# A change to a kernel

A Trainium2 kernel in raw Bass. Each change is traced through the code before it is run; then its result is given, and at the end why.

## The inputs

From the reference program:

~~~python
kernel_name = 'mk_cond_seq_d2_seqx_r8_2f1e09'
~~~

The reference program's inputs, by name, type and shape:

~~~text
x: float32 [16, 128, 128]
cond_1024: float32 [16, 128]
mask_BxS_bf0: bool [16, 128]
mask_BxSxSx11_ik0: int32 [16, 128, 128, 11]
L0_cond_w_adaln1: float32 [256, 128]
L0_cond_b_adaln1: float32 [256]
L0_cond_w_adaln2: float32 [256, 128]
L0_cond_b_adaln2: float32 [256]
L0_cond_wq: float32 [128, 128]
L0_cond_bq: float32 [128]
L0_cond_wk: float32 [128, 128]
L0_cond_bk: float32 [128]
L0_cond_wv: float32 [128, 128]
L0_cond_bv: float32 [128]
L0_cond_wo: float32 [128, 128]
L0_cond_bo: float32 [128]
L0_cond_w1: float32 [512, 128]
L0_cond_b1: float32 [512]
L0_cond_w2: float32 [128, 512]
L0_cond_b2: float32 [128]
L1_cond_W_self: float32 [128, 256]
L1_cond_b_self: float32 [128]
L1_cond_w_bias: float32 [11]
L1_cond_b_bias: float32 []
L1_cond_Wq: float32 [2, 128, 128]
L1_cond_bq: float32 [2, 128]
L1_cond_Wk: float32 [2, 128, 128]
L1_cond_bk: float32 [2, 128]
L1_cond_Wout: float32 [2, 16, 8, 128]
L1_cond_bout: float32 [2, 128]
~~~

## The kernel

This version passes the check below. Parts that the changes do not touch are left out, as marked.

~~~python
from contextlib import ExitStack
import numpy as np
import concourse.bass as bass
from concourse import mybir
ALU = mybir.AluOpType
ACT = mybir.ActivationFunctionType
AX = mybir.AxisListType
F32 = mybir.dt.float32
BF16 = mybir.dt.bfloat16
I32 = mybir.dt.int32
U8 = mybir.dt.uint8
P = 128
B = 16
NH = 16
HD = 8
MC = 4
GB = 4
NG = B // GB
GT = GB * P
M = 20
L = 11
HC = 6
CHUNK_HEAD = (0, 6, 10)
CHUNK_NEW = (0, 0, 2)
ROWS = HC * M
QK_SCALE = float(1.0 / np.sqrt(HD))
EPS = 1e-5
NEG = -9000000000000000.0
MASKED = -1e30
# ... lines 30 to 36 left out
W_NAMES = (("wq", P), ("wk", P), ("wv", P), ("wa1", 2 * P), ("cond", B), ("wa2", 2 * P), ("ws", 2 * P),
           ("wo", P), ("w1", MC * P), ("w2", MC * P), ("gq", 2 * P), ("gk", 2 * P), ("gout", 6 * HC * HD))
# ... lines 39 to 45 left out
V_NAMES = (("bq", 1), ("bk", 1), ("bv", 1), ("bo", 0), ("ba1", 2), ("ba2", 2), ("bself", 1), ("b1", MC),
           ("b2", 1), ("gbq", 2), ("gbk", 2), ("gbout", 2))
# ... lines 48 to 52 left out
V_COLS = _n
def build(nc, x, wall, vecs, bo_row, edge_w, mask_cols, mask_row, adj, out):
    with ExitStack() as ctx:
        def sb(name, shape, dt=F32):
            return ctx.enter_context(nc.sbuf_tensor(name, shape, dt))
        def sem(name):
            return ctx.enter_context(nc.semaphore(name))
        psum = ctx.enter_context(nc.psum_tensor("psum", [P, 8, 512], F32))
        w = sb("w", [P, W_COLS])
        vec = sb("vec", [P, V_COLS])
        bo_all = sb("bo_all", [P, P])
        edge_all = sb("edge_all", [P, L + 1])
        mask_c = sb("mask_c", [P, B], U8)
        mask_r = sb("mask_r", [1, B * P], U8)
        mask_neg = sb("mask_neg", [1, B * P], BF16)
        keep = sb("keep", [P, B])
# ... lines 69 to 71 left out
        head_mask = sb("head_mask", [P, NH])
        chunk_mask = sb("chunk_mask", [ROWS, HC * HD])
        batch_mask = sb("batch_mask", [B, B * P])
        ones_bf = batch_mask[0:3, 0:NH * P // 2].bitcast(BF16)
# ... lines 76 to 82 stand in the diff
        v_mem = sb("v_mem", [P, B * NH * (HD + 1)])
        v_aug = v_mem[:].rearrange("p (b h d) -> p b h d", b=B, h=NH)
        parts = sb("parts", [P, 3, 2, B * P], BF16)
        attn_all = sb("attn_all", [P, B, P])
        sfT_all = v_mem[:, 0:B * P]
# ... lines 88 to 92 left out
        norm_mem = sb("norm_mem", [P, 2 * GT])
        split_mem = sb("split_mem", [P, 4 * GT])
        xn = norm_mem[:, 0:GT].rearrange("p (b d) -> p b d", b=GB)
        nT = norm_mem[:, GT:2 * GT]
        qk32 = split_mem[:, 0:2 * GT].rearrange("p (s t) -> p s t", s=2)
        rest = split_mem[:, 2 * GT:4 * GT].rearrange("p (s t) -> p s t", s=2)
        SIDE = 2 * NH * GT
# ... lines 100 to 110 left out
        v_fixed = sb("v_fixed", [P, GB, NH, HD + 1])
        o_rows = norm_mem[:].rearrange("p (j t) -> p j t", j=2)
        den_inv = sb("den_inv", [P, NH])
        attn_g, x_bo, x1, xn2 = (split_mem[:, n * GT:(n + 1) * GT].rearrange("p (b d) -> p b d", b=GB)
                                 for n in range(4))
        attnT = norm_mem[:, 0:GT]
        n2T = norm_mem[:, GT:2 * GT]
        x1T_all = late_mem[:, 0:B * P]
        feat_all = late_mem[:, B * P:3 * B * P].rearrange("p (a t) -> p a t", a=2)
        hT = probs_mem[:].rearrange("p (c t) -> p c t", c=MC)
        nonzero = sb("nonzero", [B, GT])
        adj_int = sb("adj_int", [P, B * M * L], I32)
        adj_f = sb("adj_f", [P, B * M * L])
        edge_bias = sb("edge_bias", [P, 2, B * M])
        edge_sum = sb("edge_sum", [P, 2, B * M])
        edge_keep = sb("edge_keep", [P, 2, B * M])
        HM = NH * M
# ... lines 128 to 136 left out
        gkT = graph_mem[:, at + GB * 2 * P:at + GB * 2 * (P + M)].rearrange("p (b d m) -> p b d m", b=GB, d=2)
        key_feat = split_mem[:, 0:GB * HC * M].rearrange("p (b h m) -> p b h m", b=GB, h=HC)
        aff_max = sb("aff_max", [P, 2, 2, NH])
        gwT = probs_mem[0:ROWS, 0:6 * P]
        v_blocks = sb("v_blocks", [ROWS, 2, 6, HC, HD + 1])
        gden_inv = sb("gden_inv", [P, 2 * NH])
        gout_d = probs_mem[:, 6 * P:10 * P].rearrange("p (b d f) -> p b d f", b=2, d=2)
# ... lines 144 to 150 stand in the diff
            keep_col split_hi split_r split_mid split_done
            s_ready max_done neg_zeroed neg_hi neg_r neg_mid neg_done neg_turned neg_copied st_ready exp_done pv_done
            o_zeroed o_copied o_turned den_done norm_done
# ... lines 154 to 160 stand in the diff
        s = {n: sem(n) for n in names}
        negmax_in = [sem(f"negmax_in{j}") for j in range(GB)]
        out_done = [sem(f"out_done{j}") for j in range(GB)]
        def W(name, n=P, at=0):
            return w[:, W_AT[name] + at:W_AT[name] + at + n]
        def V(name, n=1, at=0):
            return vec[:, V_AT[name] + at:V_AT[name] + at + n]
        def bank(k):
            return psum[:, k, :]
        def group(t, g):
            return t[:, bass.ts(g, GT)]
        def known(b):
            return isinstance(b, int)
        def reuse(eng, semaphore, value, b, first):
            if not known(b) or b >= first:
                eng.wait_ge(semaphore, value)
# ... lines 177 to 185 stand in the diff
                sp.dma_start(t[row:row + n].rearrange("r (a t) -> r a t", t=NH * P),
                             ones_bf[0:n].unsqueeze(1).to_broadcast([n, SIDE // (NH * P), NH * P])).then_inc(
                                 s["stack_ones_in"], 16)
            sp.wait_ge(s["mask_neg_made"], 1)
            def stack(g, turn):
                reuse(sp, s["stack_in"], 16 * N_STACK * g, g, 1)
                sp.wait_ge(s["split_done"], g + 1)
                reuse(sp, s["st_ready"], 4 * GB * (g - 1), g, 2)
                for buf, side, which in ((q_stack, 0, Q_PARTS), (k_stack, 1, K_PARTS)):
                    for n, part in enumerate(which):
                        sp.dma_start(buf[n * HD:(n + 1) * HD, turn].rearrange("r h j t -> r h (j t)"),
                                     parts[:, part, side, bass.ts(g, GT)]).then_inc(s["stack_in"], 16)
                sp.dma_start(k_stack[ROW_MASK:ROW_MASK + 1, turn].rearrange("r h j t -> r h (j t)"),
                             group(mask_neg, g).unsqueeze(1).to_broadcast([1, NH, GT])).then_inc(
# ... lines 200 to 202 left out
            with sp.Fori(1, NG // 2) as pair:
                stack(2 * pair, 0)
                stack(2 * pair + 1, 1)
            with sp.Fori(0, NG) as g:
                for j in range(GB):
                    b = GB * g + j
                    sp.wait_ge(s["y_done"], b + 1)
                    sp.dma_start(out[bass.ds(b, 1)].rearrange("b t d -> t b d"), y_all[:, bass.ds(b, 1), :]).then_inc(out_done[j], 16)
            for j in range(GB):
# ... lines 212 to 232 stand in the diff
            nc.gpsimd.memset(head_mask[:], 1.0).then_inc(s["head_mask_a"], 1)
            nc.gpsimd.memset(chunk_mask[:], 1.0).then_inc(s["chunk_mask_a"], 1)
            pool.wait_ge(s["stack_ones_in"], 16 * 2)
            nc.gpsimd.memset(batch_mask[:], 1.0).then_inc(s["batch_mask_a"], 1)
            nc.gpsimd.memset(ones_col[:], 1.0).then_inc(s["masks_made"], 1)
            def band(t, sem_a, width, pattern):
                pool.wait_ge(sem_a, 1)
                lo = [[-width * n if n else 0, c] for n, c in pattern]
                nc.gpsimd.affine_select(out=t, in_=t, compare_op=ALU.is_ge, fill=0.0, base=0,
                                        pattern=lo, channel_multiplier=1).then_inc(sem_a, 1)
                pool.wait_ge(sem_a, 2)
                hi = [[width * n if n else 0, c] for n, c in pattern]
                nc.gpsimd.affine_select(out=t, in_=t, compare_op=ALU.is_ge, fill=0.0, base=width - 1,
                                        pattern=hi, channel_multiplier=-1).then_inc(s["masks_made"], 1)
            band(head_mask[:], s["head_mask_a"], HD, [[1, NH]])
            band(chunk_mask[:].rearrange("p (h d) -> p h d", h=HC), s["chunk_mask_a"], M, [[1, HC], [0, HD]])
            band(batch_mask[:].rearrange("p (b t) -> p b t", b=B), s["batch_mask_a"], 1, [[1, B], [0, P]])
            pool.wait_ge(s["masks_made"], 5)
            for j in range(2):
                nc.gpsimd.tensor_copy(
# ... lines 253 to 281 stand in the diff
                mb = edge_bias[:, :, bass.ds(b * M, M)]
                for d in range(2):
                    nc.gpsimd.tensor_tensor(
                        aff_b[:, j % 2, d, :].rearrange("p (h m) -> p h m", h=NH), aff[:, j % 2, d, :].rearrange("p (h m) -> p h m", h=NH),
                        mb[:, d, :].unsqueeze(1).to_broadcast([P, NH, M]), ALU.add).then_inc(s["aff_biased"], 1)
            def centre(b, j):
                pool.wait_ge(s["aff_maxed"], b + 1)
                reuse(pool, s["gw_ready"], b - 1, b, 2)
                nc.gpsimd.tensor_tensor(
                    aff_c[:, j % 2].rearrange("p d (h m) -> p (d h) m", h=NH), aff_b[:, j % 2].rearrange("p d (h m) -> p (d h) m", h=NH),
                    aff_max[:, j % 2].rearrange("p d h -> p (d h)").unsqueeze(2).to_broadcast([P, 2 * NH, M]),
                    ALU.subtract).then_inc(s["aff_centred"], 1)
            def sum_directions(b, j):
                pool.wait_ge(s["gnorm_done"], b + 1)
                reuse(pool, s["gpre_done"], b - 1, b, 2)
                nc.gpsimd.tensor_tensor(gout_sum[:, j % 2], gout_d[:, j % 2, 0], gout_d[:, j % 2, 1], ALU.add).then_inc(s["gsum_done"], 1)
            def pool_step(g, j, n=None):
                b = GB * g + j
                if not known(g) or 1 <= b <= B:
                    add_bias(b - 1, (j - 1) % GB)
                if not known(g) or 4 <= b < B + 4:
                    sum_directions(b - 4, j)
                if not known(g) or 1 <= b <= B:
                    centre(b - 1, (j - 1) % GB)
            pool.wait_ge(s["edge_mb_done"], 1)
            for j in range(2 * GB):
                pool_step(j // GB, j % GB)
            with pool.Fori(2, NG) as g:
                for j in range(GB):
                    pool_step(g, j)
            for j in range(GB):
# ... lines 313 to 325 stand in the diff
                    nc.scalar.activation(nT[:, bass.ts(j, P)], psum[:, 0, bass.ts(j, P)], ACT.Identity,
                                         scale=ada[:, 0, bass.ds(g * GB + j, 1)],
                                         bias=ada[:, 1, bass.ds(g * GB + j, 1)]).then_inc(s["nT_ready"], 1)
                act.wait_ge(s["q_ready"], g + 1)
                reuse(act, s["split_r"], g, g, 1)
# ... lines 331 to 336 stand in the diff
            def fix_values(b, j):
                reuse(act, s["pv_done"], 4 * (b - GB) + 4, b, GB)
                act.wait_ge(s["v_done"], B)
                act.wait_ge(s["keep_col"], 1)
                nc.scalar.copy(v_fixed[:, j], v_aug[:, bass.ds(b, 1)].rearrange("p b h d -> p (b h) d")).then_inc(
# ... lines 342 to 347 left out
            def copy_negmax(g, j):
                b = GB * g + j
                act.wait_ge(s["neg_turned"], b + 1)
                if not known(g) or b >= 2:
# ... lines 352 to 354 left out
                act.dma_start(q_stack[ROW_NEGMAX:ROW_NEGMAX + 3, bass.ds(g & 1, 1), :, j, :].rearrange("r g h t -> r (g h) t"), neg_rows[:, j % 2, :]).then_inc(negmax_in[j], 16)
# ... lines 356 to 359 left out
            def act_step(g, j):
                b = GB * g + j
                if not known(g) or 2 <= b < B + 2:
                    exp(b - 2, 0)
                    exp(b - 2, 1)
                if not known(g) or 3 <= b < B + 3:
                    copy_values(b - 3, (j - 3) % GB)
                if not known(g) or 1 <= b <= B:
                    fix_values(b - 1, (j - 1) % GB)
                    copy_negmax(g - (j == 0), (j - 1) % GB)
                if not known(g) or 2 <= b < B + 2:
# ... lines 371 to 373 left out
                act_step(0, j)
            with act.Fori(1, NG) as g:
                for j in range(GB):
# ... lines 377 to 386 stand in the diff
                for j in range(GB):
                    nc.scalar.activation(n2T[:, bass.ts(j, P)], psum[:, 3, bass.ts(j, P)], ACT.Identity,
                                         scale=ada[:, 2, bass.ds(g * GB + j, 1)],
                                         bias=ada[:, 3, bass.ds(g * GB + j, 1)]).then_inc(s["n2T_ready"], 1)
            def gelu(g, c):
                act.wait_ge(s["h_ready"], MC * g + c + 1)
# ... lines 393 to 404 stand in the diff
                self_features(g)
            for c in range(MC):
                gelu(NG - 1, c)
            self_features(NG - 1)
            def queries_and_keys(b, j):
                act.wait_ge(s["gq_ready"], b + 1)
                reuse(act, s["aff_ready"], b - GB + 1, b, GB)
                for d in range(2):
                    nc.scalar.activation(gqT[:, j, d, :], bank(0)[:, d * P:(d + 1) * P], ACT.Identity, scale=QK_SCALE,
                                         bias=gbq_scaled[:, d:d + 1]).then_inc(s["gqT_done"], 1)
                for d in range(2):
                    nc.scalar.activation(gkT[:, j, d, :], bank(0)[:, 2 * P + d * M:2 * P + (d + 1) * M], ACT.Identity,
                                         bias=V("gbk", 1, d)).then_inc(s["gqT_done"], 1)
            def copies(b, j):
                reuse(act, s["fT_ready"], b - GB + 1, b, GB)
                nc.scalar.copy(feat[:, j], feat_all[:, :, bass.ts(b, P)]).then_inc(s["feat_copied"], 1)
                reuse(act, s["vb_ready"], b - GB + 1, b, GB)
                nc.scalar.copy(key_feat[:, j], sfT_all[:, bass.ds(b * P, M)].unsqueeze(1).to_broadcast([P, HC, M])
# ... lines 423 to 427 left out
            def graph_weights(b, j):
                act.wait_ge(s["gw_turned"], b + 1)
                reuse(act, s["gpv_ready"], b, b, 1)
                nc.scalar.copy(gwT.rearrange("p (d t) -> p d t", d=2),
                               psum[0:ROWS, 3:5, 0:3 * P]).then_inc(s["gwT_done"], 1)
            def graph_act_step(g, j):
                b = GB * g + j
                if not known(g) or 2 <= b < B + 2:
                    graph_exp(b - 2, (j - 2) % GB)
                if not known(g) or b < B:
# ... lines 438 to 448 stand in the diff
                for j in range(GB):
                    graph_act_step(g, j)
            for j in range(2 * GB):
# ... lines 452 to 464 stand in the diff
                dve.wait_ge(stats_sem, GB * g + GB)
                nc.vector.memset(carrier[:], 0.0)
                for j in range(GB):
                    nc.vector.bn_aggr(mean_var[:, j, :], stats[:, j, :]).then_inc(mv_sem, 1)
                dve.wait_ge(mv_sem, GB * g + GB)
                nc.vector.tensor_scalar(var_eps[:], mean_var[:, :, 1], EPS, None, ALU.add).then_inc(eps_sem, 1)
            def normalise(dst, src, ready_sem):
                for j in range(GB):
                    nc.vector.tensor_scalar(dst[:, j, :], src(j), mean_var[:, j, 0:1], rstd[:, j:j + 1],
                                            ALU.subtract, ALU.mult).then_inc(ready_sem, 1)
# ... lines 475 to 514 stand in the diff
                                        AX.X, ALU.max).then_inc(s["max_done"], 1)
            def split_negmax(b):
                dve.wait_ge(s["max_done"], 4 * b + 4)
                reuse(dve, s["neg_turned"], b, b, 1)
                nc.vector.tensor_scalar(neg_parts[:, 0, :], row_max[:], -1.0, None, ALU.mult).then_inc(s["neg_hi"], 1)
                dve.wait_ge(s["neg_hi"], b + 1)
                nc.vector.scalar_tensor_tensor(neg_rest[:], row_max[:], -1.0, neg_parts[:, 0, :], ALU.mult,
                                               ALU.subtract).then_inc(s["neg_r"], 1)
# ... lines 523 to 525 left out
                nc.vector.tensor_tensor(neg_parts[:, 2, :], neg_rest[:], neg_parts[:, 1, :], ALU.subtract).then_inc(
                    s["neg_done"], 1)
            def attn_normalise(b):
                dve.wait_ge(s["o_turned"], b + 1)
                o = bank(2).rearrange("p (h d) -> p h d", h=NH)
                nc.vector.reciprocal(den_inv[:], o[:, :, HD]).then_inc(s["den_done"], 1)
                dve.wait_ge(s["den_done"], b + 1)
# ... lines 533 to 546 stand in the diff
                    if not known(g) or b < B:
                        quad_max(b, c)
                    if c == 1 and (not known(g) or 4 <= b < B + 4):
# ... lines 550 to 574 stand in the diff
                reuse(dve, s["x1_turned"], g, g, 1)
                nc.vector.tensor_tensor(x1.rearrange("p b d -> p (b d)"), bank(1), x_bo.rearrange("p b d -> p (b d)"),
                                        ALU.add).then_inc(s["x1_ready"], 1)
                dve.wait_ge(s["x1_ready"], g + 1)
# ... lines 579 to 583 left out
                nc.vector.tensor_scalar(group(x1T_all, g), bank(2), V("b2"), None, ALU.add).then_inc(s["x1T_ready"], 1)
            def x2_and_rows(g):
                dve.wait_ge(s["y_ready"], g + 1)
                dve.wait_ge(s["x1T_ready"], g + 1)
                nc.vector.tensor_tensor(feat_all[:, 0, bass.ts(g, GT)], bank(6), group(x1T_all, g), ALU.add).then_inc(
                    s["x2T_ready"], 1)
# ... lines 590 to 605 stand in the diff
            def key_blocks(b, j):
                dve.wait_ge(s["gqT_done"], 4 * b + 4)
                reuse(dve, s["aff_ready"], b - GB + 1, b, GB)
                nc.vector.tensor_tensor(
                    k_blocks[:, j].rearrange("p d (h m) -> p d h m", h=NH),
                    gkT[:, j].unsqueeze(2).to_broadcast([P, 2, NH, M]),
                    head_mask[:].unsqueeze(1).unsqueeze(3).to_broadcast([P, 2, NH, M]), ALU.mult).then_inc(s["kblk_done"], 1)
            def mask_aff(b, j):
                dve.wait_ge(s["aff_ready"], b + 1)
                reuse(dve, s["aff_biased"], 2 * (b - 2) + 2, b, 2)
                nc.vector.tensor_tensor(
                    aff[:, j % 2].rearrange("p d (h m) -> p d h m", h=NH),
                    psum[:, 6:8, 0:NH * M].rearrange("p d (h m) -> p d h m", h=NH),
                    edge_keep[:, :, bass.ds(b * M, M)].unsqueeze(2).to_broadcast([P, 2, NH, M]), ALU.mult
                ).then_inc(s["aff_masked"], 1)
            def max_aff(b, j):
                dve.wait_ge(s["aff_biased"], 2 * b + 2)
                reuse(dve, s["aff_centred"], b - 1, b, 2)
                nc.vector.tensor_reduce(aff_max[:, j % 2].rearrange("p d h -> p (d h)"),
                                        aff_b[:, j % 2].rearrange("p d (h m) -> p (d h) m", h=NH), AX.X, ALU.max).then_inc(s["aff_maxed"], 1)
            def value_blocks(b, j):
                dve.wait_ge(s["vb_ready"], b + 1)
                reuse(dve, s["gpv_ready"], b - 1, b, 2)
                nc.vector.tensor_tensor(
                    v_blocks[:, j % 2, :, :, 0:HD], psum[0:ROWS, 2, 0:6 * HC * HD].rearrange("p (k h d) -> p k h d", k=6, h=HC),
                    chunk_mask[:].rearrange("p (h d) -> p h d", h=HC).unsqueeze(1).to_broadcast([ROWS, 6, HC, HD]), ALU.mult
                ).then_inc(s["vblk_done"], 1)
            def graph_normalise(b, j):
                dve.wait_ge(s["gpv_ready"], b + 1)
                o = bank(5)[:, 0:2 * NH * (HD + 1)].rearrange("p (h d) -> p h d", h=2 * NH)
                nc.vector.reciprocal(gden_inv[:], o[:, :, HD]).then_inc(s["gden_done"], 1)
                dve.wait_ge(s["gden_done"], b + 1)
                reuse(dve, s["gsum_done"], b - 1, b, 2)
                nc.vector.tensor_tensor(gout_d[:, j % 2].rearrange("p d (h e) -> p (d h) e", h=NH), o[:, :, 0:HD],
                                        gden_inv[:].unsqueeze(2).to_broadcast([P, 2 * NH, HD]), ALU.mult).then_inc(
                                            s["gnorm_done"], 1)
            def finish(b, j):
                dve.wait_ge(s["gsum_done"], b + 1)
                dve.wait_ge(s["fT_ready"], b + 1)
                nc.vector.tensor_tensor(g_pre[:], bank(1)[:, P:2 * P], gout_sum[:, j % 2], ALU.add).then_inc(s["gpre_done"], 1)
                dve.wait_ge(s["gpre_done"], b + 1)
                nc.vector.scalar_tensor_tensor(y_all[:, bass.ds(b, 1), :].rearrange("p b d -> p (b d)"), g_pre[:], 0.0, bank(1)[:, 0:P], ALU.max, ALU.add).then_inc(
                    s["y_done"], 1)
            def graph_dve_step(g, j):
                b = GB * g + j
                if not known(g) or 1 <= b <= B:
# ... lines 652 to 663 stand in the diff
            key_blocks(0, 0)
            for j in range(2 * GB):
                graph_dve_step(j // GB, j % GB)
            with dve.Fori(2, NG - 1) as g:
                for j in range(GB):
                    graph_dve_step(g, j)
            for j in range(2 * GB + 1):
                graph_dve_step(NG - 1 + j // GB, j % GB)
        @block.tensor
        def _(pe):
            def mm(dst, lhsT, rhs, start=True, stop=True):
                return nc.tensor.matmul(dst, lhsT, rhs, start=start, stop=stop)
            pe.wait_ge(s["w_loaded"], 16)
            for n in range(4):
                mm(bank(7)[:, n * B:(n + 1) * B], W(("wa1", "wa2")[n // 2], P, n % 2 * P), W("cond", B)).then_inc(s["ada_ready"], 1)
            mm(psum[0:B, 6, 0:P], W("cond", B), W("ws", P, P)).then_inc(s["qvec_ready"], 1)
            pe.wait_ge(s["ident_made"], 2)
            def project_in(g):
# ... lines 682 to 685 left out
                pe.wait_ge(s["nT_ready"], GB * g + GB)
# ... lines 687 to 689 left out
                reuse(pe, s["v_done"], GB * g, g, 1)
                for j in range(GB):
                    t = mm(bank(3)[:, j * P:(j + 1) * P], nT[:, j * P:(j + 1) * P], W("wv"))
                t.then_inc(s["v_ready"], 1)
            project_in(0)
            with pe.Fori(1, NG) as g:
                project_in(g)
            def stacked(t, rows, g, j, h, slot=None):
                return t[0:rows, bass.ds(g % 2 if rows == ROWS_ST else g & 1, 1), h, j, :].rearrange("r g t -> r (g t)")
# ... lines 699 to 752 left out
            pe.wait_ge(s["ident_bf_made"], 1)
# ... lines 754 to 761 left out
            pe.wait_ge(s["wrest_loaded"], 16)
            pe.wait_ge(s["norm_done"], B)
# ... lines 764 to 766 left out
            pe.wait_ge(s["masks_made"], 5 + 2)
            def turn_attn(g):
# ... lines 769 to 772 left out
                t.then_inc(s["attn_turned"], 1)
            def project(g):
                pe.wait_ge(s["attnT_ready"], g + 1)
# ... lines 776 to 778 left out
                t.then_inc(s["wo_ready"], 1)
# ... lines 780 to 797 left out
            def mlp_out(g):
                pe.wait_ge(s["bank6_read"], g + 1)
# ... lines 800 to 803 left out
            def self_features(g):
                pe.wait_ge(s["x2T_ready"], g + 1)
                mm(psum[0:B, 7, :], ones_col[:], feat_all[:, 0, bass.ts(g, GT)]).then_inc(s["rowsum_ready"], 1)
# ... lines 807 to 828 left out
            pe.wait_ge(s["attnT_ready"], NG)
            pe.wait_ge(s["x1_ready"], NG)
            pe.wait_ge(s["x1T_ready"], NG)
            pe.wait_ge(s["n2T_ready"], B)
            pe.wait_ge(s["gelu_ready"], MC * NG)
            pe.wait_ge(s["bank6_read"], NG + 1)
            pe.wait_ge(s["nonzero_ready"], NG)
            def queries_and_keys(b):
                reuse(pe, s["gqT_done"], 4 * b, b, 1)
                for d in range(2):
                    mm(bank(0)[:, d * P:(d + 1) * P], W("gq", P, d * P), sfT_all[:, bass.ts(b, P)])
                for d in range(2):
                    t = mm(bank(0)[:, 2 * P + d * M:2 * P + (d + 1) * M], W("gk", P, d * P), sfT_all[:, bass.ds(b * P, M)])
                t.then_inc(s["gq_ready"], 1)
            def turn_weights(b, j):
                pe.wait_ge(s["gw_ready"], b + 1)
                reuse(pe, s["gwT_done"], b, b, 1)
                for d in range(2):
                    for c in range(3):
                        h = CHUNK_HEAD[c]
                        t = nc.tensor.transpose(psum[0:ROWS, 3 + d, c * P:(c + 1) * P], gw[:, j % 2, d, h * M:h * M + ROWS], ident[:])
                t.then_inc(s["gw_turned"], 1)
            def graph_values(b, j):
                pe.wait_ge(s["gwT_done"], b + 1)
                pe.wait_ge(s["vblk_done"], b + 1)
                reuse(pe, s["gnorm_done"], b, b, 1)
                for d in range(2):
                    for c in range(3):
                        first = CHUNK_NEW[c]
                        at = (d * NH + CHUNK_HEAD[c] + first) * (HD + 1)
                        n = (HC - first) * (HD + 1)
                        t = mm(bank(5)[:, at:at + n], gwT[:, (d * 3 + c) * P:(d * 3 + c + 1) * P],
                               v_blocks[:, j % 2, 3 * d + c, first:, :].rearrange("p h d -> p (h d)"))
                t.then_inc(s["gpv_ready"], 1)
# ... lines 863 to 868 left out
            def affinities(g, j):
# ... lines 870 to 873 left out
                for d in range(2):
                    t = mm(bank(6 + d)[:, 0:NH * M], gqT[:, j, d, :], k_blocks[:, j, d, :])
                t.then_inc(s["aff_ready"], 1)
            def value_projection(b, j):
                pe.wait_ge(s["key_feat_copied"], b + 1)
                reuse(pe, s["vblk_done"], b, b, 1)
                mm(psum[0:ROWS, 2, 0:6 * HC * HD], key_feat[:, j].rearrange("p h m -> p (h m)"),
                   W("gout", 6 * HC * HD)).then_inc(s["vb_ready"], 1)
            def graph_pe_step(g, j):
# ... lines 883 to 900 stand in the diff
                for j in range(GB):
                    graph_pe_step(g, j)
            for j in range(2 * GB):
                graph_pe_step(NG - 1 + j // GB, j % GB)
def kernel(**inputs):
# ... lines 906 to 909 left out
    def dh(v):
        return v.reshape(NH, HD, *v.shape[1:]).swapaxes(0, 1).reshape(v.shape)
    adj = a("mask_BxSxSx11_ik0")
    columns = {
# ... lines 914 to 920 left out
        "gout": np.concatenate([m[h:h + HC].reshape(HC * HD, P).T for m in a("L1_cond_Wout") for h in CHUNK_HEAD], axis=1),
    }
    vectors = {
        "bq": dh(a("L0_cond_bq"))[:, None], "bk": dh(a("L0_cond_bk"))[:, None], "bv": a("L0_cond_bv")[:, None],
        "ba1": a("L0_cond_b_adaln1").reshape(2, P).T, "ba2": a("L0_cond_b_adaln2").reshape(2, P).T,
        "bself": a("L1_cond_b_self")[:, None], "b1": a("L0_cond_b1").reshape(MC, P).T, "b2": a("L0_cond_b2")[:, None],
        "gbq": a("L1_cond_bq").T, "gbk": a("L1_cond_bk").T, "gbout": a("L1_cond_bout").T,
    }
    arrays = {
        "x": a("x"),
        "wall": np.concatenate([columns[n] for n, _ in W_NAMES], axis=1),
        "vecs": np.concatenate([vectors[n] for n, size in V_NAMES if size], axis=1),
        "bo_row": a("L0_cond_bo").reshape(1, P),
        "edge_w": np.concatenate([a("L1_cond_w_bias").reshape(1, L), a("L1_cond_b_bias").reshape(1, 1)], axis=1),
        "mask_cols": np.ascontiguousarray(a("mask_BxS_bf0").T),
        "mask_row": np.ascontiguousarray(a("mask_BxS_bf0").reshape(1, B * P)),
        "adj": np.stack([adj[:, :, :M].transpose(1, 0, 2, 3).reshape(P, B * M * L),
                         adj[:, :M].transpose(2, 0, 1, 3).reshape(P, B * M * L)]),
# ... lines 939 to 948 left out
~~~

## The check

Each version is built for the chip and then run in the instruction-level simulator with its race detector on. The run must end, and the outputs must be finite and agree with the reference within bounds. A version can fail by a data race, a semaphore race, a deadlock, NaN or inf, wrong values, a read of memory that it has not written, or a refusal by the build. The simulator fills memory that was never written with NaN and refuses most reads of bytes that still belong to an earlier tile. The race detector takes semaphore waits and drains, with what follows from them, as order. Queue order serves between TensorE's matmuls and transposes, except in the row-tile case below; on another engine it does not order a compute instruction's write after an earlier compute instruction's read, whatever the distance. It also counts as data races, when nothing orders them, two engines on one PSUM bank and 32-partition quadrant, reads included; two matmuls from different row tiles of one tiling mode into one bank and quadrant; and two Pool instructions in which different Q7 cores both read or both write the same 16 partitions, the cores being counted from each operand's start partition. A wait on an engine's compute instruction covers its earlier compute instructions. Most reads of SBUF or PSUM bytes last written under another tensor's name are refused, padding included.

## Change 1, to the kernel above

~~~diff
--- before.py
+++ after.py
@@ -76,7 +76,7 @@
         minus_half = sb("minus_half", [P, GB])
         bq_scaled = sb("bq_scaled", [P, 1])
         gbq_scaled = sb("gbq_scaled", [P, 2])
-        bself_bout = sb("bself_bout", [P, 1])
+        bout_sum = sb("bout_sum", [P, 1])
         ada = sb("ada", [P, 4, B])
         q_vec = sb("q_vec", [B, P])
         x_all = sb("x_all", [P, B, P])
@@ -144,7 +144,7 @@
         gout_sum = split_mem[:, 4 * P:6 * P].rearrange("p (b f) -> p b f", b=2)
         g_pre = sb("g_pre", [P, P])
         y_all = attn_all
-        names = """x_loaded w_loaded wrest_loaded small_loaded ones_made ident_made ident_bf_made masks_made
+        names = """x_first_loaded vec_loaded x_loaded edge_added bout_made feat_ready bq_made w_loaded wrest_loaded small_loaded ones_made ident_made ident_bf_made masks_made
             head_mask_a chunk_mask_a chunk_mask_b batch_mask_a batch_mask_b keep_made mask_neg_made bias_made condT_in ada_ready ada_done qvec_ready bank6_read
             stack_in stack_ones_in v_fixed_in
             ln1_stats ln1_mv ln1_eps ln1_rstd xn_ready xT_ready nT_ready q_ready k_ready v_ready qk_copied v_done
@@ -154,7 +154,7 @@
             attn_g_ready attn_turned attnT_ready wo_ready x_bo_ready x1_ready ln2_stats ln2_mv ln2_eps ln2_rstd
             xn2_ready x1_turned xn2_turned x1T_ready n2T_ready h_ready gelu_ready y_ready x2T_ready rowsum_ready
             nonzero_ready sf_ready sfT_done
-            adj_loaded adj_cast edge_prod edge_bias_done edge_sum_done edge_keep_done edge_neg_done edge_mb_done
+            adj0_loaded adj1_loaded adj_cast edge_prod edge_bias_done edge_sum_done edge_keep_done edge_neg_done edge_mb_done
             gq_ready gk_ready gqT_done kblk_done aff_ready aff_masked aff_biased aff_maxed aff_centred gw_ready
             gw_turned gwT_done feat_copied key_feat_copied vb_ready vblk_done gpv_ready fT_ready gden_done
             gnorm_done gsum_done gpre_done y_done""".split()
@@ -177,9 +177,10 @@
         block = ctx.enter_context(nc.Block())
         @block.sync
         def _(sp):
-            sp.dma_start(x_all[:, 0:GB, :], x[0:GB].rearrange("b t d -> t b d")).then_inc(s["x_loaded"], 16)
+            sp.dma_start(x_all[:, 0:GB, :], x[0:GB].rearrange("b t d -> t b d")).then_inc(s["x_first_loaded"], 16)
             sp.dma_start(w[:, 0:W_FIRST], wall[:, 0:W_FIRST]).then_inc(s["w_loaded"], 16)
             sp.dma_start(x_all[:, GB:, :], x[GB:].rearrange("b t d -> t b d")).then_inc(s["x_loaded"], 16)
+            sp.dma_start(adj_int[:], adj[0]).then_inc(s["adj0_loaded"], 16)
             sp.dma_start(w[:, W_FIRST:], wall[:, W_FIRST:]).then_inc(s["wrest_loaded"], 16)
             sp.wait_ge(s["ones_made"], 1)
             for t, row, n in ((q_all, ROW_MASK, 1), (k_all, ROW_NEGMAX, 3)):
@@ -212,21 +213,30 @@
                 sp.wait_ge(out_done[j], 16 * NG)
         @block.gpsimd
         def _(pool):
-            nc.gpsimd.memset(ones_bf, 1.0).then_inc(s["ones_made"], 1)
+            nc.gpsimd.memset(minus_half[:], -0.5).then_inc(s["masks_made"], 1)
             nc.gpsimd.memset(ident[:], 0.0).then_inc(s["ident_made"], 1)
             pool.wait_ge(s["ident_made"], 1)
             nc.gpsimd.affine_select(out=ident[:], in_=ident[:], compare_op=ALU.not_equal, fill=1.0, base=0,
                                     pattern=[[-1, P]], channel_multiplier=1).then_inc(s["ident_made"], 1)
-            nc.gpsimd.memset(minus_half[:], -0.5).then_inc(s["masks_made"], 1)
             pool.wait_ge(s["ident_made"], 2)
             nc.gpsimd.tensor_copy(ident_bf[:], ident[:]).then_inc(s["ident_bf_made"], 1)
+            nc.gpsimd.memset(ones_bf, 1.0).then_inc(s["ones_made"], 1)
             nc.gpsimd.memset(neg_all[:], 0.0).then_inc(s["neg_zeroed"], 1)
             pool.wait_ge(s["masks_made"], 1)
             def rstd_of(eps_sem, rstd_sem, g):
                 pool.wait_ge(eps_sem, g + 1)
                 nc.gpsimd.tensor_tensor(rstd[:], var_eps[:], minus_half[:], ALU.pow).then_inc(rstd_sem, 1)
-            with pool.Fori(0, NG) as g:
-                rstd_of(s["ln1_eps"], s["ln1_rstd"], g)
+            def split_low(g):
+                mid, lo = (parts[:, n, :, bass.ts(g, GT)] for n in (1, 2))
+                pool.wait_ge(s["split_r"], g + 1)
+                nc.gpsimd.tensor_copy(mid, rest).then_inc(s["split_mid"], 1)
+                pool.wait_ge(s["split_mid"], g + 1)
+                nc.gpsimd.tensor_tensor(lo, rest, mid, ALU.subtract).then_inc(s["split_done"], 1)
+            rstd_of(s["ln1_eps"], s["ln1_rstd"], 0)
+            with pool.Fori(0, NG - 1) as g:
+                rstd_of(s["ln1_eps"], s["ln1_rstd"], g + 1)
+                split_low(g)
+            split_low(NG - 1)
             pool.wait_ge(s["keep_made"], 1)
             nc.gpsimd.tensor_copy(v_aug[:, :, :, HD], keep[:].unsqueeze(2).to_broadcast([P, B, NH])).then_inc(
                 s["keep_col"], 1)
@@ -253,29 +263,53 @@
                     v_blocks[:, j, :, :, HD],
                     chunk_mask[:].rearrange("p (h d) -> p h d", h=HC)[:, :, 0].unsqueeze(1).to_broadcast([ROWS, 6, HC])
                 ).then_inc(s["masks_made"], 1)
+            labels = adj_int[:].bitcast(F32).rearrange("p (e l) -> p e l", l=L)
+            terms = adj_f[:].rearrange("p (e l) -> p e l", l=L)
+            added = 0
+            def add_labels(out, a, b):
+                nonlocal added
+                if added:
+                    pool.wait_ge(s["edge_added"], added)
+                nc.gpsimd.tensor_tensor(out, a, b, ALU.add).then_inc(s["edge_added"], 1)
+                added += 1
+            def add_tree(first, source, total):
+                add_labels(terms[:, :, 0:5], first[:, :, 0:5], first[:, :, 5:10])
+                add_labels(terms[:, :, 0:2], terms[:, :, 0:2], terms[:, :, 2:4])
+                add_labels(terms[:, :, 0], terms[:, :, 0], terms[:, :, 1])
+                add_labels(terms[:, :, 4], terms[:, :, 4], source[:, :, 10])
+                add_labels(total, terms[:, :, 0], terms[:, :, 4])
             for d in range(2):
                 if d:
-                    pool.wait_ge(s["edge_bias_done"], d)
-                pool.dma_start(adj_int[:], adj[d]).then_inc(s["adj_loaded"], 16)
-                pool.wait_ge(s["adj_loaded"], 16 * (d + 1))
-                if d:
-                    pool.wait_ge(s["edge_sum_done"], d)
-                nc.gpsimd.tensor_copy(adj_f[:], adj_int[:]).then_inc(s["adj_cast"], 1)
+                    pool.dma_start(adj_int[:], adj[d]).then_inc(s["adj1_loaded"], 16)
+                pool.wait_ge(s[f"adj{d}_loaded"], 16)
+                nc.gpsimd.tensor_copy(adj_int[:].bitcast(F32), adj_int[:]).then_inc(s["adj_cast"], 1)
                 pool.wait_ge(s["adj_cast"], d + 1)
-                nc.gpsimd.tensor_tensor(
-                    adj_int[:].bitcast(F32).rearrange("p (e l) -> p e l", l=L), adj_f[:].rearrange("p (e l) -> p e l", l=L),
-                    edge_all[:, 0:L].unsqueeze(1).to_broadcast([P, B * M, L]), ALU.mult).then_inc(s["edge_prod"], 1)
+                nc.gpsimd.tensor_tensor(terms, labels, edge_all[:, 0:L].unsqueeze(1).to_broadcast([P, B * M, L]),
+                                        ALU.mult).then_inc(s["edge_prod"], 1)
+                pool.wait_ge(s["edge_prod"], d + 1)
+                add_tree(terms, terms, edge_bias[:, d, :])
+                add_tree(labels, labels, edge_sum[:, d, :])
+                pool.wait_ge(s["edge_added"], added)
             def fixed_copies(g):
-                pool.wait_ge(s["norm_done"], GB * g + GB)
+                pool.wait_ge(s["norm_done"], B)
                 reuse(pool, s["attn_turned"], g, g, 1)
                 nc.gpsimd.tensor_copy(attn_g, attn_all[:, bass.ts(g, GB), :]).then_inc(s["attn_g_ready"], 1)
                 reuse(pool, s["x1_ready"], g, g, 1)
                 nc.gpsimd.tensor_tensor(x_bo, x_all[:, bass.ts(g, GB), :],
                                         bo_all[:].unsqueeze(1).to_broadcast([P, GB, P]), ALU.add).then_inc(s["x_bo_ready"], 1)
                 rstd_of(s["ln2_eps"], s["ln2_rstd"], g)
+            def add_bout(g):
+                pool.wait_ge(s["bank6_read"], g + 2)
+                nc.gpsimd.tensor_tensor(feat_all[:, 1, bass.ts(g, GT)], group(sfT_all, g), bout_sum[:].to_broadcast([P, GT]),
+                                        ALU.add).then_inc(s["feat_ready"], 1)
+            pool.wait_ge(s["bout_made"], 1)
             fixed_copies(0)
-            with pool.Fori(1, NG) as g:
-                fixed_copies(g)
+            fixed_copies(1)
+            with pool.Fori(0, NG - 2) as g:
+                add_bout(g)
+                fixed_copies(g + 2)
+            add_bout(NG - 2)
+            add_bout(NG - 1)
             def add_bias(b, j):
                 pool.wait_ge(s["aff_masked"], b + 1)
                 reuse(pool, s["aff_maxed"], b - 1, b, 2)
@@ -313,13 +347,16 @@
                 pool_step(NG, j)
         @block.scalar
         def _(act):
-            act.dma_start(vec[:], vecs).then_inc(s["small_loaded"], 16)
+            act.dma_start(vec[:], vecs).then_inc(s["vec_loaded"], 16)
             act.dma_start(mask_c[:], mask_cols).then_inc(s["small_loaded"], 16)
             act.dma_start(mask_r[:], mask_row).then_inc(s["small_loaded"], 16)
             act.dma_start(bo_all[:], bo_row.to_broadcast([P, P])).then_inc(s["small_loaded"], 16)
             act.dma_start(edge_all[:], edge_w.to_broadcast([P, L + 1])).then_inc(s["small_loaded"], 16)
+            act.wait_ge(s["vec_loaded"], 16)
+            nc.scalar.activation(bq_scaled[:], V("bq"), ACT.Copy, scale=QK_SCALE).then_inc(s["bq_made"], 1)
+            act.wait_ge(s["bq_made"], 1)
             act.wait_ge(s["ada_done"], 4)
-            act.wait_ge(s["bias_made"], 3)
+            act.wait_ge(s["keep_made"], 1)
             def project_in(g):
                 act.wait_ge(s["xT_ready"], g + 1)
                 for j in range(GB):
@@ -331,6 +368,13 @@
                 nc.scalar.activation(qk32[:, 0, :], bank(1), ACT.Identity, scale=QK_SCALE, bias=bq_scaled[:]).then_inc(s["qk_copied"], 1)
                 act.wait_ge(s["k_ready"], g + 1)
                 nc.scalar.activation(qk32[:, 1, :], bank(2), ACT.Identity, bias=V("bk")).then_inc(s["qk_copied"], 1)
+                act.wait_ge(s["v_ready"], g + 1)
+                for j in range(GB):
+                    b = g * GB + j
+                    nc.scalar.activation(
+                        v_aug[:, bass.ds(b, 1), :, 0:HD].rearrange("p b h d -> p (b h) d"),
+                        psum[:, 3, bass.ts(j, P)].rearrange("p (h d) -> p h d", h=NH), ACT.Copy,
+                        scale=keep[:, bass.ds(b, 1)]).then_inc(s["v_done"], 1)
             project_in(0)
             with act.Fori(1, NG) as g:
                 project_in(g)
@@ -377,10 +421,6 @@
                     act_step(g, j)
             for j in range(3):
                 act_step(NG, j)
-            def attn_out(g):
-                act.wait_ge(s["attn_turned"], g + 1)
-                reuse(act, s["wo_ready"], g, g, 1)
-                nc.scalar.activation(attnT, bank(0), ACT.Identity, bias=V("bv")).then_inc(s["attnT_ready"], 1)
             def modulate(g):
                 act.wait_ge(s["xn2_turned"], g + 1)
                 reuse(act, s["h_ready"], MC * g, g, 1)
@@ -393,12 +433,9 @@
                 nc.scalar.activation(hT[:, c, :], bank(4 + c % 2), ACT.Gelu, bias=V("b1", 1, c)).then_inc(s["gelu_ready"], 1)
             def self_features(g):
                 act.wait_ge(s["sf_ready"], g + 1)
-                nc.scalar.activation(group(sfT_all, g), bank(6), ACT.Identity, bias=V("bself")).then_inc(s["sfT_done"], 1)
-                nc.scalar.activation(feat_all[:, 1, bass.ts(g, GT)], bank(6), ACT.Identity, bias=bself_bout[:]).then_inc(s["bank6_read"], 1)
-            attn_out(0)
+                nc.scalar.activation(group(sfT_all, g), bank(6), ACT.Identity, bias=V("bself")).then_inc(s["bank6_read"], 1)
             modulate(0)
             with act.Fori(0, NG - 1) as g:
-                attn_out(g + 1)
                 for c in range(MC):
                     gelu(g, c)
                 modulate(g + 1)
@@ -438,11 +475,13 @@
                     copies(b, j)
                 if not known(g) or 2 <= b < B + 2:
                     graph_weights(b - 2, (j - 2) % GB)
-                if not known(g) or b + 2 < B:
-                    queries_and_keys(b + 2, (j + 2) % GB)
+                if not known(g) or b + 3 < B:
+                    queries_and_keys(b + 3, (j + 3) % GB)
             act.wait_ge(s["bank6_read"], NG + 1)
-            queries_and_keys(0, 0)
-            queries_and_keys(1, 1)
+            act.wait_ge(s["bias_made"], 1)
+            for b in range(3):
+                queries_and_keys(b, b)
+            act.wait_ge(s["feat_ready"], NG)
             for j in range(GB):
                 graph_act_step(0, j)
             with act.Fori(1, NG - 1) as g:
@@ -452,13 +491,6 @@
                 graph_act_step(NG - 1 + j // GB, j % GB)
         @block.vector
         def _(dve):
-            dve.wait_ge(s["small_loaded"], 16 * 5)
-            nc.vector.tensor_scalar(keep[:], mask_c[:], -1.0, 1.0, ALU.mult, ALU.add).then_inc(s["keep_made"], 1)
-            nc.vector.tensor_scalar(mask_neg[:], mask_r[:], MASKED, None, ALU.mult).then_inc(s["mask_neg_made"], 1)
-            nc.vector.tensor_scalar(bq_scaled[:], V("bq"), QK_SCALE, None, ALU.mult).then_inc(s["bias_made"], 1)
-            nc.vector.tensor_scalar(gbq_scaled[:], V("gbq", 2), QK_SCALE, None, ALU.mult).then_inc(s["bias_made"], 1)
-            nc.vector.scalar_tensor_tensor(bself_bout[:], V("bself"), V("gbout", 1, 0), V("gbout", 1, 1),
-                                           ALU.add, ALU.add).then_inc(s["bias_made"], 1)
             def layer_stats(src, stats_sem, mv_sem, eps_sem, g):
                 for j in range(GB):
                     nc.vector.bn_stats(stats[:, j, :], src(j)).then_inc(stats_sem, 1)
@@ -475,40 +507,35 @@
             def batch_of_x(g, j):
                 return x_all[:, bass.ds(g * GB + j, 1), :].rearrange("p b d -> p (b d)")
             def ln1(g):
-                dve.wait_ge(s["x_loaded"], 32)
+                dve.wait_ge(*((s["x_loaded"], 16) if not known(g) else (s["x_first_loaded"], 16)))
                 layer_stats(lambda j: batch_of_x(g, j), s["ln1_stats"], s["ln1_mv"], s["ln1_eps"], g)
                 dve.wait_ge(s["ln1_rstd"], g + 1)
                 reuse(dve, s["xT_ready"], g, g, 1)
                 normalise(xn, lambda j: batch_of_x(g, j), s["xn_ready"])
-            def values_and_split(g):
-                dve.wait_ge(s["v_ready"], g + 1)
-                for j in range(GB):
-                    b = g * GB + j
-                    nc.vector.tensor_scalar(
-                        v_aug[:, bass.ds(b, 1), :, 0:HD].rearrange("p b h d -> p (b h) d"),
-                        bank(3)[:, bass.ts(j, P)].rearrange("p (h d) -> p h d", h=NH), keep[:, bass.ds(b, 1)], None, ALU.mult
-                    ).then_inc(s["v_done"], 1)
+            def split_high(g):
                 dve.wait_ge(s["qk_copied"], 2 * g + 2)
                 part = [parts[:, n, :, bass.ts(g, GT)] for n in range(3)]
                 nc.vector.tensor_copy(part[0], qk32).then_inc(s["split_hi"], 1)
                 dve.wait_ge(s["split_hi"], g + 1)
+                reuse(dve, s["split_done"], g, g, 1)
                 nc.vector.tensor_tensor(rest, qk32, part[0], ALU.subtract).then_inc(s["split_r"], 1)
-                dve.wait_ge(s["split_r"], g + 1)
-                nc.vector.tensor_copy(part[1], rest).then_inc(s["split_mid"], 1)
-                dve.wait_ge(s["split_mid"], g + 1)
-                nc.vector.tensor_tensor(part[2], rest, part[1], ALU.subtract).then_inc(s["split_done"], 1)
-            dve.wait_ge(s["keep_made"], 1)
             ln1(0)
+            dve.wait_ge(s["vec_loaded"], 16)
             dve.wait_ge(s["ada_ready"], 4)
             for n, name in enumerate(("ba1", "ba1", "ba2", "ba2")):
                 nc.vector.tensor_scalar(ada[:, n, :], bank(7)[:, n * B:(n + 1) * B], V(name, 1, n % 2), 1.0 - n % 2,
                                         ALU.add, ALU.add).then_inc(s["ada_done"], 1)
             dve.wait_ge(s["qvec_ready"], 1)
             nc.vector.tensor_copy(q_vec[:], psum[0:B, 6, 0:P]).then_inc(s["bank6_read"], 1)
+            dve.wait_ge(s["small_loaded"], 16 * 4)
+            nc.vector.tensor_scalar(keep[:], mask_c[:], -1.0, 1.0, ALU.mult, ALU.add).then_inc(s["keep_made"], 1)
+            nc.vector.tensor_scalar(mask_neg[:], mask_r[:], MASKED, None, ALU.mult).then_inc(s["mask_neg_made"], 1)
+            nc.vector.tensor_scalar(gbq_scaled[:], V("gbq", 2), QK_SCALE, None, ALU.mult).then_inc(s["bias_made"], 1)
+            nc.vector.tensor_scalar(bout_sum[:], V("gbout", 1, 0), V("gbout", 1, 1), None, ALU.add).then_inc(s["bout_made"], 1)
             with dve.Fori(0, NG - 1) as g:
                 ln1(g + 1)
-                values_and_split(g)
-            values_and_split(NG - 1)
+                split_high(g)
+            split_high(NG - 1)
             def quad_max(b, c):
                 dve.wait_ge(s["s_ready"], 4 * b + c + 1)
                 nc.vector.tensor_reduce(row_max[:, 4 * c:4 * c + 4], bank(4 + c % 2).rearrange("p (h k) -> p h k", h=4),
@@ -533,14 +560,6 @@
                 nc.vector.tensor_tensor(attn_all[:, bass.ds(b, 1), :].rearrange("p b (h d) -> p (b h) d", h=NH), o[:, :, 0:HD],
                                         den_inv[:].unsqueeze(2).to_broadcast([P, NH, HD]), ALU.mult).then_inc(
                                             s["norm_done"], 1)
-            def edge_total(d):
-                dve.wait_ge(s["adj_cast"], d + 1)
-                nc.vector.tensor_reduce(edge_sum[:, d, :], adj_f[:].rearrange("p (e l) -> p e l", l=L),
-                                        AX.X, ALU.add).then_inc(s["edge_sum_done"], 1)
-            def edge_weighted(d):
-                dve.wait_ge(s["edge_prod"], d + 1)
-                nc.vector.tensor_reduce(edge_bias[:, d, :], adj_int[:].bitcast(F32).rearrange("p (e l) -> p e l", l=L),
-                                        AX.X, ALU.add).then_inc(s["edge_bias_done"], 1)
             def dve_step(g, j):
                 b = GB * g + j
                 for c in range(4):
@@ -550,25 +569,21 @@
                         attn_normalise(b - 4)
                 if not known(g) or b < B:
                     split_negmax(b)
-            dve.wait_ge(s["nT_ready"], B)
+            dve.wait_ge(s["v_done"], B)
             for k in (0, 3):
                 nc.vector.memset(bank(k), 0.0).then_inc(s["o_zeroed"], 1)
             dve.wait_ge(s["neg_zeroed"], 1)
             for j in range(GB):
                 dve_step(0, j)
-                if j == 1:
-                    edge_total(0)
-                if j == 2:
-                    edge_weighted(0)
             with dve.Fori(1, NG) as g:
                 for j in range(GB):
                     dve_step(g, j)
             for j in range(GB):
-                if j == 0:
-                    edge_total(1)
-                if j == 1:
-                    edge_weighted(1)
                 dve_step(NG, j)
+            def attn_out(g):
+                dve.wait_ge(s["attn_turned"], g + 1)
+                reuse(dve, s["wo_ready"], g, g, 1)
+                nc.vector.tensor_scalar(attnT, bank(0), V("bv"), None, ALU.add).then_inc(s["attnT_ready"], 1)
             def x1_and_norm(g):
                 dve.wait_ge(s["wo_ready"], g + 1)
                 dve.wait_ge(s["x_bo_ready"], g + 1)
@@ -590,16 +605,17 @@
                 dve.wait_ge(s["rowsum_ready"], g + 1)
                 nc.vector.scalar_tensor_tensor(nonzero[:], psum[0:B, 7, :], 0.0, group(batch_mask, g), ALU.not_equal,
                                                ALU.mult).then_inc(s["nonzero_ready"], 1)
+            attn_out(0)
             x1_and_norm(0)
             with dve.Fori(0, NG - 1) as g:
+                attn_out(g + 1)
                 x1_and_norm(g + 1)
                 x2_and_rows(g)
-            dve.wait_ge(s["edge_sum_done"], 2)
+            dve.wait_ge(s["edge_added"], 20)
             nc.vector.tensor_scalar(edge_keep[:], edge_sum[:], 0.0, None, ALU.is_gt).then_inc(s["edge_keep_done"], 1)
             dve.wait_ge(s["edge_keep_done"], 1)
             nc.vector.tensor_scalar(edge_sum[:], edge_keep[:], -NEG, NEG, ALU.mult, ALU.add).then_inc(s["edge_neg_done"], 1)
             dve.wait_ge(s["edge_neg_done"], 1)
-            dve.wait_ge(s["edge_bias_done"], 2)
             nc.vector.scalar_tensor_tensor(edge_bias[:], edge_bias[:], edge_all[:, L:L + 1], edge_sum[:], ALU.add,
                                            ALU.add).then_inc(s["edge_mb_done"], 1)
             x2_and_rows(NG - 1)
@@ -652,12 +668,12 @@
                     mask_aff(b - 1, (j - 1) % GB)
                 if not known(g) or 4 <= b < B + 4:
                     graph_normalise(b - 4, j)
+                if not known(g) or 2 <= b < B + 2:
+                    value_blocks(b - 2, (j - 2) % GB)
                 if not known(g) or b + 1 < B:
                     key_blocks(b + 1, (j + 1) % GB)
                 if not known(g) or 1 <= b <= B:
                     max_aff(b - 1, (j - 1) % GB)
-                if not known(g) or 2 <= b < B + 2:
-                    value_blocks(b - 2, (j - 2) % GB)
                 if not known(g) or 5 <= b < B + 5:
                     finish(b - 5, (j - 5) % GB)
             dve.wait_ge(s["masks_made"], 5 + 2)
@@ -883,18 +899,18 @@
                 b = GB * g + j
                 if not known(g) or b < B:
                     affinities(g, j)
+                if not known(g) or 3 <= b < B + 3:
+                    graph_values(b - 3, (j - 3) % GB)
                 if not known(g) or 1 <= b <= B:
                     value_projection(b - 1, (j - 1) % GB)
-                if not known(g) or 3 <= b < B + 3:
-                    graph_values(b - 3, (j - 3) % GB)
                 if not known(g) or 4 <= b < B + 4:
                     turn_features(b - 4, j)
                 if not known(g) or 2 <= b < B + 2:
                     turn_weights(b - 2, (j - 2) % GB)
-                if not known(g) or b + 2 < B:
-                    queries_and_keys(b + 2)
-            queries_and_keys(0)
-            queries_and_keys(1)
+                if not known(g) or b + 3 < B:
+                    queries_and_keys(b + 3)
+            for b in range(3):
+                queries_and_keys(b)
             for j in range(GB):
                 graph_pe_step(0, j)
             with pe.Fori(1, NG - 1) as g:
~~~

### Trace

1. Hunks, in diff order.
 - `bself_bout` becomes `bout_sum`, [P,1].
 - New semaphores: x_first_loaded, vec_loaded, edge_added, bout_made, feat_ready, bq_made, adj0/adj1_loaded.
 - SP loads adj[0]; the first x load gets its own semaphore.
 - Pool: memsets reordered, `split_low` added, label sums as add trees on adj_int, adj_f, edge_bias and edge_sum, then `add_bout`.
 - ACT: makes bq_scaled, scales V out of bank 3, loses `attn_out`, drops the second bank 6 read, runs queries_and_keys three ahead.
 - DVE: constants later, `split_high`, no edge reductions, `attn_out` on bank 0, value_blocks earlier.
 - PE: graph_values before value_projection, queries three ahead.

2. Loads. Is each count exact? vec has vec_loaded alone, and small_loaded keeps four DMAs (mask_c, mask_r, bo_all, edge_all) against `16 * 4`. ln1(0) takes x_first_loaded 16 and reads batches 0..3. ln1(g+1) in the Fori has an unknown index, so it takes x_loaded 16 and reads batches 4..15. Pool reads edge_all and bo_all only after keep_made, which DVE raises after the 64. Each wait needs a semaphore's full total, so no partial count can satisfy it.

3. Constants. bq_scaled is written by ACT after vec_loaded 16, and `act.wait_ge(s["bq_made"], 1)` orders its later read. V("bk") is under the same vec wait. DVE waits vec_loaded before V(name), gbq and gbout. keep reaches ACT through keep_made 1, gbq_scaled through bias_made 1, bout_sum reaches Pool through bout_made 1. bout_sum adds the two gbout columns, and sfT already carries bself, so the value equals the old one up to rounding.

4. First-phase deadlock? ACT now needs ada_done 4 and keep_made, both issued on DVE after ln1(0). ln1(0) needs ln1_rstd 1, and Pool supplies it after its memsets and masks_made 1 from minus_half. DVE then waits for ada_ready, qvec_ready and DMAs; the DMAs that ACT issues stand before ACT's first wait, and the rest needs nothing from ACT. It starts.

5. Split. DVE trip 0: ln1(1), then split_high(0) waits qk_copied 2. Pool trip 0: rstd(1) on ln1_eps 2, then split_low(0) on split_r 1. DVE trip 1: ln1(2) posts eps 3, and Pool answers after split_low(0), whose input is already posted. split_high(1) waits split_done 1 before rewriting `rest`. Last: split_high(3) waits split_done 3, which Pool gives in trip 2 after rstd(3), already served because ln1(3) precedes it. qk32 is rewritten by ACT after split_r g, whose DVE instruction covers the earlier split_hi read. Pool's `lo` follows `split_mid` g+1. SP waits split_done g+1, and part 0 lies behind split_r, which Pool awaited. rstd(g+1) is written after ln1_eps g+2, a DVE instruction later than normalise(g).

6. V on ACT. Bank 3 is read after v_ready g+1, and PE rewrites it after v_done GB*g. keep is a [P,1] scale, the form ada already has. Columns 0:HD are disjoint from Pool's column HD. DVE zeroes banks 0 and 3 after v_done 16. These are ACT's last instructions in the phase, so its bank 0 reads are covered too. The same wait also implies that PE has read nT for the last group.

7. Edge trees. In tree one, terms[0:5] += [5:10], then [0:2] += [2:4], then [0] += [1], then [4] += [10], and the total is [0]+[4]. Entries 0..3 carry 5..8, entry 4 carries 9 and 10: eleven labels, each once. Tree two writes terms from labels and takes labels[10], so labels stay intact. Each add waits for the previous count. The first add has no edge_added wait, but edge_prod d+1 precedes it. Per d there are ten adds. Is adj_int free for the second DMA? `pool.wait_ge(s["edge_added"], added)` with 10 comes first, covering the cast and the product too. The in-place cast converts each 4-byte element at its own address. DVE waits edge_added 20 = 2*10 before edge_sum and edge_bias, so the removed edge_sum_done and edge_bias_done waits have a replacement. All operands are in SBUF and start at partition 0, so the Q7 core mapping agrees; the Trainium skill's warning about different cores does not apply, and waits stand there anyway.

8. attn_out on DVE. bank(0) is read after attn_turned g+1; attnT is rewritten after wo_ready g. attnT overlays o_rows, and PE's attn_turned transposes follow norm_done B, so the old readers are finished. The PE waits around bank 0 are left out, but the semaphore attnT_ready keeps its counts. Could the order block? x1_and_norm(g+1) already needed wo_ready g+2, hence attn_out(g+1). Its only new predecessor is x1_and_norm(g), and the old ACT order already put modulate(g), fed by that normalisation, before attn_out(g+1). The PE lines that place x1's transposes are left out.

9. add_bout. bank6_read is 1 (q_vec) plus one per self_features, so group g needs g+2: exact. Pool: copies 0, 1; trip 0 add_bout(0), copies 2; trip 1 add_bout(1), copies 3; then add_bout(2), (3). Does add_bout(0) wait on copies 2? self_features(0) follows modulate(1), which needs copies 1 only. Trip 1: self_features(1) follows modulate(2), which needs copies 2, done in trip 0. No cycle. `norm_done` B is a stronger wait, satisfied by the attention phase, which asks nothing of this Pool section. ACT reads feat_all[1] after feat_ready 4. sfT_done loses its increment. Printed readers of sfT use bank6_read (g+2 in add_bout, NG+1 in the graph phase), and no printed line waits for sfT_done.

10. split_mem reuse: attn_g lands on qk32 after norm_done B; DVE writes x1 over `rest` after x_bo_ready, a Pool instruction later than its split reads.

11. Graph, three ahead. Prologue 0, 1, 2; step b makes b+3 in slot (j+3)%4. ACT for b'=4 (step 1) waits aff_ready 1, so slot 0 is read. Middle b'=10: aff_ready 7 covers batch 6, the slot's former owner. Last: step 12 makes 15; the Fori ends at b=11, making 14. PE for b' waits gqT_done 4b', i.e. ACT's b'-1, done in ACT step b'-4, while PE is in step b'-3. Bank 0 is safe.

12. New orders. DVE step b: normalise(b-4) needs gpv_ready b-3 (PE step b-1), value_blocks(b-2) needs vb_ready b-1 (PE step b-1). PE step b: graph_values(b-3) needs gwT_done and vblk_done b-2 (steps b-1) and gnorm_done b-3 (DVE step b, early); value_projection(b-1) needs vblk_done b-1 (DVE step b, right after normalise). DVE waits on nothing from PE step b before those. ACT copies(b) needs fT_ready b-3, PE step b, which up to that point asks of ACT only step b-1. No cycle; v_blocks slot reuse still has gpv_ready b-1.

13. Weighing. No fault is found. The riskiest new access is Pool reading `rest` while DVE prepares the next group, closed by `reuse(dve, s["split_done"], g, g, 1)`. Left over are unprinted PE lines around attn_out and any unseen waiter of sfT_done. The forecast is a pass.

Verdict before the run: it passes the check (chance of passing: 84 in 100).

### Result

The version passed the check.

## Why change 1 passed

A near version failed with a data race:

~~~text
PsumBankConflict: PSUM bank conflict (core 0): DVE WRITE(psum) and the earlier PE WRITE(psum) both use PSUM bank 3, partitions 0-31, and nothing orders them: the earlier instruction is PE instruction #45 and engine DVE is only synchronized with PE instructions through #41.
Prior Instruction I-2289 :  PE Matmult out=[dt.float32@psum_set+1920:[[4096, 128], [1, 128]]] in=[dt.float32@w_set+256:[[3120, 128], [1, 128]], dt.float32@norm_mem_set+896:[[1024, 128], [1, 128]]] start_tensor_calc=True stop_tensor_calc=True tile_size=(128, 128) tile_position=(0, 0)  update:S[v_ready]++1
[cut]
~~~

From that version to this one:

~~~diff
--- before.py
+++ after.py
@@ -155,5 +155,5 @@
             xn2_ready x1_turned xn2_turned x1T_ready n2T_ready h_ready gelu_ready y_ready x2T_ready rowsum_ready
             nonzero_ready sf_ready sfT_done
-            adj_loaded adj_cast edge_prod edge_bias_done edge_sum_done edge_keep_done edge_neg_done edge_mb_done
+            adj0_loaded adj1_loaded adj_cast edge_prod edge_bias_done edge_sum_done edge_keep_done edge_neg_done edge_mb_done
             gq_ready gk_ready gqT_done kblk_done aff_ready aff_masked aff_biased aff_maxed aff_centred gw_ready
             gw_turned gwT_done feat_copied key_feat_copied vb_ready vblk_done gpv_ready fT_ready gden_done
@@ -181,5 +181,5 @@
             sp.dma_start(w[:, 0:W_FIRST], wall[:, 0:W_FIRST]).then_inc(s["w_loaded"], 16)
             sp.dma_start(x_all[:, GB:, :], x[GB:].rearrange("b t d -> t b d")).then_inc(s["x_loaded"], 16)
-            sp.dma_start(adj_int[:], adj[0]).then_inc(s["adj_loaded"], 16)
+            sp.dma_start(adj_int[:], adj[0]).then_inc(s["adj0_loaded"], 16)
             sp.dma_start(w[:, W_FIRST:], wall[:, W_FIRST:]).then_inc(s["wrest_loaded"], 16)
             sp.wait_ge(s["ones_made"], 1)
@@ -281,6 +281,6 @@
             for d in range(2):
                 if d:
-                    pool.dma_start(adj_int[:], adj[d]).then_inc(s["adj_loaded"], 16)
-                pool.wait_ge(s["adj_loaded"], 16 * (d + 1))
+                    pool.dma_start(adj_int[:], adj[d]).then_inc(s["adj1_loaded"], 16)
+                pool.wait_ge(s[f"adj{d}_loaded"], 16)
                 nc.gpsimd.tensor_copy(adj_int[:].bitcast(F32), adj_int[:]).then_inc(s["adj_cast"], 1)
                 pool.wait_ge(s["adj_cast"], d + 1)
@@ -570,5 +570,5 @@
                 if not known(g) or b < B:
                     split_negmax(b)
-            dve.wait_ge(s["nT_ready"], B)
+            dve.wait_ge(s["v_done"], B)
             for k in (0, 3):
                 nc.vector.memset(bank(k), 0.0).then_inc(s["o_zeroed"], 1)
~~~

The easiest place to break is DVE's zeroing of banks 0 and 3. Before the change DVE itself ran `dve.wait_ge(s["v_ready"], g + 1)` and read bank 3, so it stood behind PE's value matmuls. The change moves that wait and read to ACT. `nT_ready` at B shows that ACT has written nT, which the last group's value matmuls still have to read.

This version has `dve.wait_ge(s["v_done"], B)`. `v_done` is raised by ACT's four copies per group, each behind `act.wait_ge(s["v_ready"], g + 1)`. So 16 means that PE's last bank 3 write and ACT's last read are over, and ACT's earlier bank 0 reads with them.

The near version kept the `nT_ready` wait. Its message names a DVE write and PE #45 on bank 3, with DVE synchronized only through #41. #45 updates `v_ready`; its input norm_mem+896 (nT, j = 3) and output psum+1920 (bank 3, column 384) match the last `wv` matmul of `project_in`. The DVE write is the memset of bank 3, the only DVE write to that bank in the printed code.

The deciding rule comes from the check and the message: two engines on one bank and quadrant need an order. The PSUM page describes the same collision on trn2. The adj semaphore split also differs, but the message does not concern it; its effect alone was not run.

The trace in hindsight. The forecast was right. Step 6 decided it: it names `v_done` 16 before the zeroing of banks 0 and 3 and says that PE is past its last nT reads, though it does not spell out PE's bank 3 write. Step 13 ranked the Pool read of `rest` as riskiest; the near run points at bank 3.

Step 8 is false in "Its only new predecessor is x1_and_norm(g)": on DVE, from the second trip on, `x2_and_rows(g-1)` also precedes `attn_out(g+1)`. The pass shows that this does not block.

Step 8 also rested on left-out PE lines, as did the `sfT_done` doubt in step 9 and the `turn_features` claim in step 12. The pass settles these for the simulator only.

To carry over. When a PSUM read moves from one engine to another, check every later write of that bank by the old reader: the removed wait may have been its only order behind the matmuls, and it now needs one that covers both the matmuls and the new reader.
